# Sliding-window rotary attention gated by an int4 SwiGLU FFN, with residual

A Trainium2 kernel in raw Bass, and a series of changes to it. Each change is traced through the code, then its result is given.

The kernel normalises `x`, transposes it on the tensor engine and keeps it as a high and a low part, `xh` and `xl`, so that each product with it takes three matmuls per 128-row block. A first phase dequantises int4 weights on the vector engine, runs the gated FFN over 11 tiles of hidden units and leaves its SiLU in `gate`. A second phase walks eight key-value groups in two batch halves, with projection, rotary embedding, masked softmax, attention and output projection summed into `acc`. At the end `acc` is multiplied by `gate` and `x` is added. Each engine has its own program, and counting semaphores order every shared SBUF buffer and PSUM bank between them.

## The inputs

The reference program's inputs, by name, type and shape:

~~~text
L0_attn_x: float32 [4, 256, 512]
L0_attn_wq: float32 [512, 4096]
L0_attn_wk: float32 [512, 1024]
L0_attn_wv: float32 [512, 1024]
L0_attn_wo: float32 [4096, 512]
L0_ffn_w1: int32 [5504, 64]
L0_ffn_s1: float32 [11008]
L0_ffn_w2: int32 [5504, 64]
L0_ffn_s2: float32 [11008]
L0_ffn_w3: int32 [5504, 64]
L0_ffn_s3: float32 [11008]
~~~

## The kernel

This version passes the check below.

~~~python
from contextlib import ExitStack
import numpy as np
import concourse.bass as bass
from concourse import mybir
B, SEQ, D = 4, 256, 512
HD, NQ, NKV = 128, 32, 8
GH = NQ // NKV
HALF = HD // 2
F = 1376
GROUP = 64
P = 128
TOK = B * SEQ
NT = TOK // P
DT = D // P
IT = 512
FT = -(-F // P)
FR = F - (FT - 1) * P
PK = D // 2
R2 = F * D // 2 // GROUP // P
EPS = 1e-5
SM = float(HD) ** -0.5
NEG = -3.0e38
RING = 5
CHUNKS = 6 + GH
ALL_W = CHUNKS * NKV
C_COS, C_SIN, C_MASK, C_ID, C_W = 0, SEQ, 2 * SEQ, 2 * SEQ + 3 * P, 2 * SEQ + 4 * P
def build(nc, x, wq, wk, wv, wo, w1, s1, w2, s2, w3, s3, const, out):
    f32, f32r, i32 = mybir.dt.float32, mybir.dt.float32r, mybir.dt.int32
    ALU, ACT = mybir.AluOpType, mybir.ActivationFunctionType
    x_v = x.rearrange("b (t p) d -> p (b t) d", p=P)
    out_v = out.rearrange("b (t p) d -> p (b t) d", p=P)
    wq_v = wq.rearrange("(t p) n -> p t n", p=P)
    wk_v = wk.rearrange("(t p) n -> p t n", p=P)
    wv_v = wv.rearrange("(t p) n -> p t n", p=P)
    w13_v = [w.rearrange("(h r) c -> h (r c)", r=PK // GROUP) for w in (w1, w3)]
    s13_v = [s.rearrange("(h g) -> h g", g=D // GROUP) for s in (s1, s3)]
    w2_v = w2.rearrange("(p r) c -> p (r c)", r=R2)
    s2_v = s2.rearrange("(p g) -> p g", g=2 * R2)
    ctx = ExitStack()
    with ctx:
        def sb(name, shape, dt, at=ctx):
            return at.enter_context(nc.sbuf_tensor(name, shape, dt))
        def sem(name):
            return ctx.enter_context(nc.semaphore(name))
        gate = sb("gate", [P, NT, D], f32)
        cst = sb("cst", [P, C_W], f32)
        cos, sin = cst[:, C_COS:C_COS + SEQ], cst[:, C_SIN:C_SIN + SEQ]
        mask, ident = cst[:, C_MASK:C_MASK + 3 * P], cst[:, C_ID:C_ID + P]
        raw = sb("raw", [P, RING, D], f32)
        xh = sb("xh", [P, DT, TOK], f32r)
        xl = sb("xl", [P, DT, TOK], f32r)
        main = ctx.enter_context(ExitStack())
        ffn = ctx.enter_context(ExitStack())
        packed = sb("packed", [P, 4, 2, PK], i32, ffn)
        s13 = sb("s13", [P, FT, 2, D // GROUP], f32, ffn)
        nib = sb("nib", [P, 2, 2 * PK], i32, ffn)
        W13 = sb("W13", [P, 2, 2, D], f32, ffn)
        W13h = sb("W13h", [P, 2, 2, DT, P], f32r, ffn)
        W13l = sb("W13l", [P, 2, 2, DT, P], f32r, ffn)
        act_h = sb("act_h", [P, 2, IT], f32, ffn)
        NR2 = 11
        packed2 = sb("packed2", [P, 2, NR2 * GROUP], i32, ffn)
        nib2 = sb("nib2", [P, 2, NR2 * GROUP], i32, ffn)
        s2s = sb("s2s", [P, 2 * R2], f32, ffn)
        W2h = sb("W2h", [P, FT, D], f32r, ffn)
        W2l = sb("W2l", [P, FT, D], f32r, ffn)
        stat = sb("stat", [P, NT, 6], f32, ffn)
        mv = sb("mv", [P, NT, 2], f32, ffn)
        std = sb("std", [P, 4, NT], f32, ffn)
        early = ffn.enter_context(ExitStack())
        xn = sb("xn", [P, NT, D], f32, early)
        W2n = sb("W2n", [P, R2, 2, GROUP], f32, early)
        early.close()
        hid_hl = sb("hid_hl", [P, 2, 2, 2, TOK], f32r, ffn)
        hh = [hid_hl[:, s // 2, 0, s % 2, :] for s in range(4)]
        hl = [hid_hl[:, s // 2, 1, s % 2, :] for s in range(4)]
        ffn.close()
        wih = sb("wih", [P, 6, DT, P], f32r, main)
        wil = sb("wil", [P, 6, DT, P], f32r, main)
        woh = sb("woh", [P, GH, D], f32r, main)
        wol = sb("wol", [P, GH, D], f32r, main)
        q = sb("q", [P, 2, GH, IT], f32, main)
        k = sb("k", [P, 2, IT], f32, main)
        vT = sb("vT", [P, IT], f32, main)
        vh = sb("vh", [P, 2, IT // P, HD], f32r, main)
        vl = sb("vl", [P, 2, IT // P, HD], f32r, main)
        swap = sb("swap", [P, 2, IT], f32, main)
        probs = sb("probs", [P, 2 * GH, 3 * P], f32, main)
        mx = sb("mx", [P, 2 * GH, 2], f32, main)
        pace = sb("pace", [P, 2], f32, main)
        nmx = sb("nmx", [P, 2 * GH, 2], f32, main)
        rsum = sb("rsum", [P, 2 * GH, 2], f32, main)
        rinv = sb("rinv", [P, 2 * GH, 2], f32, main)
        ph = sb("ph", [P, 3, GH * P], f32r, main)
        pl = sb("pl", [P, 3, GH * P], f32r, main)
        oh = sb("oh", [P, 4, GH, P], f32r, main)
        ol = sb("ol", [P, 4, GH, P], f32r, main)
        acc = sb("acc", [P, NT, D], f32, main)
        bank = [ctx.enter_context(nc.psum_tensor(f"bank{i}", [P, 512], f32)) for i in range(8)]
        S_B, PJ_B, T_B, O_B = bank[0:2], bank[2:4], bank[4:6], bank[6:8]
        const_in, s13_in, s2_in, out_done = sem("const_in"), sem("s13_in"), sem("s2_in"), sem("out_done")
        x_in = [sem(f"x_in{i}") for i in range(4)]
        w13_in = [sem(f"w13_in{i}") for i in range(4)]
        w2_in = [sem(f"w2_in{i}") for i in range(2)]
        raw_in = [sem(f"raw_in{i}") for i in range(RING)]
        zeroed, stats_done, mv_done, ln_small, std_done = (
            sem("zeroed"), sem("stats_done"), sem("mv_done"), sem("ln_small"), sem("std_done"))
        xn_done, xT_ps, xh_done, xl_done = sem("xn_done"), sem("xT_ps"), sem("xh_done"), sem("xl_done")
        nib_done, W13_done, W13_ps, W13h_done, W13l_done = (
            sem("nib_done"), sem("W13_done"), sem("W13_ps"), sem("W13h_done"), sem("W13l_done"))
        nib2_done, W2_done, W2_ps, W2h_done = sem("nib2_done"), sem("W2_done"), sem("W2_ps"), sem("W2h_done")
        ab_ps, silu_done, h_done, hh_done, hl_done = (
            sem("ab_ps"), sem("silu_done"), sem("h_done"), sem("hh_done"), sem("hl_done"))
        ffn_ps, ffn_read, gate_done = sem("ffn_ps"), sem("ffn_read"), sem("gate_done")
        scores_ps, masked, nmax_done, exp_done, rinv_done, probs_done = (
            sem("scores_ps"), sem("masked"), sem("nmax_done"), sem("exp_done"), sem("rinv_done"),
            sem("probs_done"))
        proj_ps, cos_done, swapped, sin_done, rope_done = (
            sem("proj_ps"), sem("cos_done"), sem("swapped"), sem("sin_done"), sem("rope_done"))
        vT_done, v_ps, vh_done, vl_done = sem("vT_done"), sem("v_ps"), sem("vh_done"), sem("vl_done")
        pT_ps, ph_done, pl_done = sem("pT_ps"), sem("ph_done"), sem("pl_done")
        o_ps, oh_done, ol_done = sem("o_ps"), sem("oh_done"), sem("ol_done")
        y_ps, acc_done = sem("y_ps"), sem("acc_done")
        wh_done, wl_done = sem("wh_done"), sem("wl_done")
        gated, final = sem("gated"), sem("final")
        def wait(eng, s, value):
            if isinstance(value, int) and value <= 0:
                return
            eng.wait_ge(s, value)
        def cnt(per, g, bp, c):
            return 2 * per * g + (per * bp + c)
        def spread(ap, *sizes):
            return ap.to_broadcast(list(sizes))
        block = ctx.enter_context(nc.Block())
        def wo_chunk(g, h):
            return CHUNKS * g + (6 + h)
        def in_chunk(g, c):
            return CHUNKS * g + c
        @block.sync
        def _(sp):
            for i in range(4):
                sp.dma_start(xn[:, 2 * i:2 * i + 2, :], x_v[:, 2 * i:2 * i + 2, :]).then_inc(x_in[i], 16)
                if i == 0:
                    sp.dma_start(cst[:, :], const).then_inc(const_in, 16)
            def load13(t):
                rows = P if t < FT - 1 else FR
                wait(sp, nib_done, t - 3)
                for m in range(2):
                    sp.dma_start(packed[0:rows, t % 4, m, :], w13_v[m][t * P:t * P + rows, :]) \
                        .then_inc(w13_in[t % 4], 16)
            sp.wait_ge(zeroed, 3)
            for m in range(2):
                sp.dma_start(s13[:, 0:FT - 1, m, :],
                             s13_v[m][0:(FT - 1) * P, :].rearrange("(t p) g -> p t g", p=P)).then_inc(s13_in, 16)
                sp.dma_start(s13[0:FR, FT - 1, m, :], s13_v[m][(FT - 1) * P:F, :]).then_inc(s13_in, 16)
            load13(0)
            load13(1)
            sp.dma_start(s2s[:, :], s2_v).then_inc(s2_in, 16)
            for i in range(4):
                r0, r1 = NR2 * i, min(NR2 * i + NR2, R2)
                wait(sp, nib2_done, i - 1)
                sp.dma_start(packed2[:, i % 2, 0:(r1 - r0) * GROUP],
                             w2_v[:, r0 * GROUP:r1 * GROUP]).then_inc(w2_in[i % 2], 16)
                if i < 2:
                    load13(2 + i)
            for t in range(4, FT):
                load13(t)
            def load_in(w, g, c):
                src = (wk_v, wv_v)[c][:, :, bass.ds(g * HD, HD)] if c < 2 else \
                    wq_v[:, :, bass.ds(g * (GH * HD) + (c - 2) * HD, HD)]
                s = w if isinstance(w, int) else c + CHUNKS
                sp.dma_start(raw[:, s % RING, :].rearrange("p (t n) -> p t n", t=DT), src) \
                    .then_inc(raw_in[s % RING], 16)
            for c in range(6):
                wait(sp, wl_done, c - RING + 1)
                load_in(c, 0, c)
            def group_loads(g, last):
                for h in range(GH):
                    wait(sp, wl_done, wo_chunk(g, h) - RING + 1)
                    sp.dma_start(raw[:, (6 + h) % RING, :], wo[bass.ds(g * (GH * HD) + h * HD, HD), :]) \
                        .then_inc(raw_in[(6 + h) % RING], 16)
                if not last:
                    for c in range(6):
                        wait(sp, wl_done, in_chunk(g + 1, c) - RING + 1)
                        load_in(None, g + 1, c)
            group_loads(0, False)
            with sp.Fori(1, NKV - 1) as g:
                group_loads(g, False)
            group_loads(NKV - 1, True)
            for t in range(NT + RING):
                if t < NT:
                    if t < RING:
                        sp.wait_ge(wl_done, ALL_W + t - RING + 1)
                    else:
                        sp.wait_ge(final, t - RING + 1)
                    sp.dma_start(raw[:, (ALL_W + t) % RING, :], x_v[:, t, :]).then_inc(raw_in[(ALL_W + t) % RING], 16)
                if t >= RING:
                    sp.wait_ge(final, t - RING + 1)
                    sp.dma_start(out_v[:, t - RING, :], gate[:, t - RING, :]).then_inc(out_done, 16)
            sp.wait_ge(out_done, 16 * NT)
        @block.gpsimd
        def _(pool):
            def hid_lo(t, s4):
                for half in range(2):
                    pool.wait_ge(hh_done, 2 * t + (half + 1))
                    cols = slice(half * IT, half * IT + IT)
                    nc.gpsimd.tensor_tensor(hl[s4][:, cols], act_h[:, half, :], hh[s4][:, cols].bitcast(f32),
                                            ALU.subtract).then_inc(hl_done, 1)
            for t in range(2):
                hid_lo(t, t)
            with pool.Fori(0, 2) as v:
                for j in range(4):
                    hid_lo(4 * v + (2 + j), (2 + j) % 4)
            hid_lo(FT - 1, (FT - 1) % 4)
            def w_lo(w, slot, hi, lo):
                pool.wait_ge(wh_done, w + 1)
                nc.gpsimd.tensor_tensor(lo, raw[:, slot, :], hi.bitcast(f32), ALU.subtract).then_inc(wl_done, 1)
            def flat(ap):
                return ap.rearrange("p t n -> p (t n)")
            def lo_in(g, c):
                w_lo(in_chunk(g, c), c % RING, flat(wih[:, c]), flat(wil[:, c]))
            def lo_wo(g, h):
                w_lo(wo_chunk(g, h), (6 + h) % RING, woh[:, h, :], wol[:, h, :])
            def sin_part(g, bp, c):
                s = (5 * bp + c) % 2
                pool.wait_ge(swapped, cnt(5, g, bp, c + 1))
                v = swap[:, s, :].rearrange("p (b n) -> p b n", b=2)
                nc.gpsimd.tensor_tensor(v, v, spread(sin.unsqueeze(1), P, 2, SEQ), ALU.mult).then_inc(sin_done, 1)
            pool.wait_ge(gate_done, 1)
            for c in range(6):
                lo_in(0, c)
            for c in range(5):
                sin_part(0, 0, c)
            def step(g, bp, last):
                ng, nbp = (g, 1) if bp == 0 else (g + 1, 0)
                more = not (last and bp == 1)
                w = bp == 0
                nxt = w and not last
                if more:
                    sin_part(ng, nbp, 0)
                if w:
                    lo_wo(g, 0)
                    lo_wo(g, 1)
                if more:
                    sin_part(ng, nbp, 1)
                if w:
                    lo_wo(g, 2)
                    lo_wo(g, 3)
                if nxt:
                    lo_in(g + 1, 0)
                    lo_in(g + 1, 1)
                if more:
                    sin_part(ng, nbp, 2)
                    sin_part(ng, nbp, 3)
                if nxt:
                    lo_in(g + 1, 2)
                    lo_in(g + 1, 3)
                if more:
                    sin_part(ng, nbp, 4)
                if nxt:
                    lo_in(g + 1, 4)
                    lo_in(g + 1, 5)
            def group(g, last=False):
                step(g, 0, last)
                step(g, 1, last)
            group(0)
            with pool.Fori(1, NKV - 1) as g:
                group(g)
            group(NKV - 1, True)
        @block.scalar
        def _(act):
            act.wait_ge(ln_small, 1)
            nc.scalar.activation(std[:, 1, :], std[:, 0, :], ACT.Sqrt).then_inc(std_done, 1)
            for i in range(NT):
                act.wait_ge(xT_ps, i + 1)
                nc.scalar.activation(xh[:, :, i * P:(i + 1) * P],
                                     bank[i % 4][:, :].rearrange("p (t n) -> p t n", t=DT),
                                     ACT.Copy).then_inc(xh_done, 1)
            def w13_hi(t, s2_):
                for m in range(2):
                    act.wait_ge(W13_ps, 2 * t + (m + 1))
                    wait(act, ab_ps, 4 * t - 4)
                    nc.scalar.activation(W13h[:, s2_, m].rearrange("p t n -> p (t n)"), bank[m][:, :],
                                         ACT.Copy).then_inc(W13h_done, 1)
            def hidden(t, u, s4):
                for half in range(2):
                    act.wait_ge(ab_ps, 4 * t + (2 * half + 1))
                    wait(act, hl_done, 2 * t + (half - 1))
                    nc.scalar.activation(act_h[:, half, :], bank[2 + 2 * half][:, :], ACT.Silu) \
                        .then_inc(silu_done, 1)
                for half in range(2):
                    act.wait_ge(h_done, 2 * t + (half + 1))
                    wait(act, ffn_ps, 8 * u - 8)
                    nc.scalar.activation(hh[s4][:, half * IT:half * IT + IT], act_h[:, half, :],
                                         ACT.Copy).then_inc(hh_done, 1)
            def w2_hi(t):
                act.wait_ge(W2_ps, t + 1)
                nc.scalar.activation(W2h[:, t, :].rearrange("h (p j) -> h j p", j=4)[0:(P if t < FT - 1 else FR)],
                                     bank[6 + t % 2][0:(P if t < FT - 1 else FR), :]
                                     .rearrange("h (j p) -> h j p", j=4), ACT.Copy).then_inc(W2h_done, 1)
            w13_hi(0, 0)
            w13_hi(1, 1)
            hidden(0, 0, 0)
            for t in range(6):
                w2_hi(t)
            w13_hi(2, 0)
            hidden(1, 0, 1)
            for t in range(6, FT):
                w2_hi(t)
            with act.Fori(0, 2) as v:
                for j in range(4):
                    w13_hi(4 * v + (3 + j), (3 + j) % 2)
                    hidden(4 * v + (2 + j), 2 * v + (1 + j // 2), (2 + j) % 4)
            hidden(FT - 1, FT // 2, (FT - 1) % 4)
            act.wait_ge(ffn_read, FT + 6 * NT)
            for i in range(2):
                nc.scalar.activation(gate[:, 4 * i:4 * i + 4, :], gate[:, 4 * i:4 * i + 4, :], ACT.Silu) \
                    .then_inc(gate_done, 1)
            def w_hi(slot, use, hi):
                act.wait_ge(raw_in[slot], 16 * use)
                nc.scalar.activation(hi, raw[:, slot, :], ACT.Copy).then_inc(wh_done, 1)
            def hi_in(g, c):
                wait(act, proj_ps, cnt(6, g, -1, c + 1))
                w_hi(c % RING, 2 * g + (c // RING + 1), wih[:, c].rearrange("p t n -> p (t n)"))
            def hi_wo(g, h):
                wait(act, y_ps, 8 * g)
                w_hi((6 + h) % RING, 2 * g + ((6 + h) // RING + 1), woh[:, h, :])
            def halves(g, bp, c):
                a = 5 * bp + c
                act.wait_ge(proj_ps, cnt(6, g, bp, (c + 2 if c else 1)))
                wait(act, rope_done, cnt(5, g, bp, c - 1))
                src = PJ_B[(c + 1 if c else 0) % 2]
                nc.scalar.activation(swap[0:HALF, a % 2, :], src[HALF:P, :], ACT.Copy)
                nc.scalar.activation(swap[HALF:P, a % 2, :], src[0:HALF, :], ACT.Copy).then_inc(swapped, 1)
            def v_out(g, bp):
                act.wait_ge(proj_ps, cnt(6, g, bp, 2))
                wait(act, v_ps, cnt(1, g, bp, 0))
                nc.scalar.activation(vT[:, :], PJ_B[1][:, :], ACT.Copy).then_inc(vT_done, 1)
            def v_hi(g, bp, t_bank):
                act.wait_ge(v_ps, cnt(1, g, bp, 1))
                wait(act, o_ps, cnt(4, g, bp, -4))
                nc.scalar.activation(vh[:, bp].rearrange("p t n -> p (t n)"), t_bank[:, :],
                                     ACT.Copy).then_inc(vh_done, 1)
            def exps(g, bp, b, h):
                s = 4 * b + h
                act.wait_ge(nmax_done, cnt(8, g, bp, s + 1))
                for i, (c0, c1) in enumerate(((0, P), (P, 3 * P))):
                    e = nc.scalar.activation(probs[:, s, c0:c1], probs[:, s, c0:c1], ACT.Exp,
                                             bias=nmx[:, s, i:i + 1], scale=SM, accum_out=rsum[:, s, i:i + 1])
                e.then_inc(exp_done, 1)
            def p_hi(g, bp, b, r):
                j = 4 * b + r
                act.wait_ge(pT_ps, cnt(6, g, bp, 3 * b + r + 1))
                wait(act, o_ps, cnt(4, g, bp, 2 * b))
                nc.scalar.activation(ph[:, r, :], T_B[(7 * bp + j) % 2][:, :], ACT.Copy).then_inc(ph_done, 1)
            def o_hi(g, bp, j):
                act.wait_ge(o_ps, cnt(4, g, bp, j + 1))
                wait(act, y_ps, cnt(4, g, bp, j - 3))
                nc.scalar.activation(oh[:, j].rearrange("p h n -> p (h n)"), O_B[j % 2][:, :],
                                     ACT.Copy).then_inc(oh_done, 1)
            for c in range(6):
                hi_in(0, c)
            halves(0, 0, 0)
            v_out(0, 0)
            halves(0, 0, 1)
            v_hi(0, 0, T_B[1])
            for c in range(2, 5):
                halves(0, 0, c)
            def step(g, bp, last):
                ng, nbp = (g, 1) if bp == 0 else (g + 1, 0)
                more = not (last and bp == 1)
                w = bp == 0
                nxt = w and not last
                for h in range(GH):
                    exps(g, bp, 0, h)
                if more:
                    halves(ng, nbp, 0)
                    v_out(ng, nbp)
                if w:
                    hi_wo(g, 0)
                    hi_wo(g, 1)
                for r in range(3):
                    p_hi(g, bp, 0, r)
                if more:
                    halves(ng, nbp, 1)
                if w:
                    hi_wo(g, 2)
                    hi_wo(g, 3)
                if more:
                    v_hi(ng, nbp, T_B[(7 * bp + 3) % 2])
                o_hi(g, bp, 0)
                o_hi(g, bp, 1)
                if nxt:
                    hi_in(g + 1, 0)
                    hi_in(g + 1, 1)
                for h in range(GH):
                    exps(g, bp, 1, h)
                if more:
                    halves(ng, nbp, 2)
                    halves(ng, nbp, 3)
                if nxt:
                    hi_in(g + 1, 2)
                    hi_in(g + 1, 3)
                for r in range(3):
                    p_hi(g, bp, 1, r)
                if more:
                    halves(ng, nbp, 4)
                o_hi(g, bp, 2)
                o_hi(g, bp, 3)
                if nxt:
                    hi_in(g + 1, 4)
                    hi_in(g + 1, 5)
            def group(g, last=False):
                step(g, 0, last)
                step(g, 1, last)
            group(0)
            with act.Fori(1, NKV - 1) as g:
                group(g)
            group(NKV - 1, True)
        @block.vector
        def _(dve):
            nc.vector.memset(gate[:, :, :], 0.0).then_inc(zeroed, 1)
            nc.vector.memset(s13[:, FT - 1, :, :], 0.0).then_inc(zeroed, 1)
            nc.vector.memset(packed[:, (FT - 1) % 4, :, :], 0).then_inc(zeroed, 1)
            nc.vector.memset(W2h[FR:P, FT - 1, :].bitcast(f32), 0.0).then_inc(zeroed, 1)
            nc.vector.memset(W2l[FR:P, FT - 1, :].bitcast(f32), 0.0).then_inc(zeroed, 1)
            for i in range(NT):
                dve.wait_ge(x_in[i // 2], 16)
                nc.vector.bn_stats(stat[:, i, :], xn[:, i, :]).then_inc(stats_done, 1)
            for i in range(NT):
                dve.wait_ge(stats_done, i + 1)
                nc.vector.bn_aggr(mv[:, i, :], stat[:, i, :]).then_inc(mv_done, 1)
            dve.wait_ge(mv_done, NT)
            nc.vector.tensor_scalar(std[:, 0, :], mv[:, :, 1], EPS, None, ALU.add).then_inc(ln_small, 1)
            dve.wait_ge(std_done, 1)
            nc.vector.reciprocal(std[:, 2, :], std[:, 1, :]).then_inc(ln_small, 1)
            dve.wait_ge(ln_small, 2)
            nc.vector.tensor_tensor(std[:, 3, :], std[:, 2, :], std[:, 2, :], ALU.mult).then_inc(ln_small, 1)
            dve.wait_ge(ln_small, 3)
            nc.vector.tensor_tensor(std[:, 1, :], std[:, 3, :], std[:, 0, :], ALU.mult).then_inc(ln_small, 1)
            dve.wait_ge(ln_small, 4)
            nc.vector.tensor_scalar(std[:, 3, :], std[:, 1, :], -0.5, 1.5, ALU.mult, ALU.add).then_inc(ln_small, 1)
            dve.wait_ge(ln_small, 5)
            nc.vector.tensor_tensor(std[:, 1, :], std[:, 3, :], std[:, 2, :], ALU.mult).then_inc(ln_small, 1)
            dve.wait_ge(ln_small, 6)
            for i in range(NT):
                nc.vector.tensor_scalar(xn[:, i, :], xn[:, i, :], mv[:, i, 0:1], std[:, 1, i:i + 1],
                                        ALU.subtract, ALU.mult).then_inc(xn_done, 1)
            def x_lo(i):
                dve.wait_ge(xh_done, i + 1)
                cols = slice(i * P, (i + 1) * P)
                nc.vector.tensor_tensor(xl[:, :, cols], bank[i % 4][:, :].rearrange("p (t n) -> p t n", t=DT),
                                        xh[:, :, cols].bitcast(f32), ALU.subtract).then_inc(xl_done, 1)
            def dequant13(t, s4, use):
                dve.wait_ge(w13_in[s4], 32 * use)
                wait(dve, W13_done, t)
                src = packed[:, s4].rearrange("p m c -> p (m c)")
                nc.vector.tensor_scalar(nib[:, 0, :], src, 4, None, ALU.arith_shift_right)
                nc.vector.tensor_scalar(nib[:, 1, :], src, 15, 8, ALU.bitwise_and, ALU.bitwise_xor) \
                    .then_inc(nib_done, 1)
                dve.wait_ge(nib_done, t + 1)
                wait(dve, W13_ps, 2 * t - 2)
                n = [nib[:, i, :].rearrange("p (g c) -> p g c", c=GROUP) for i in range(2)]
                sc = s13[:, bass.ds(t, 1), :, :].rearrange("p o m (g n) -> p n (o m g)", n=2)
                o = W13[:, s4 % 2].rearrange("p m (g n c) -> p n (m g) c", n=2, c=GROUP)
                GS = 2 * DT
                nc.vector.tensor_tensor(o[:, 0], n[0], spread(sc[:, 0].unsqueeze(2), P, GS, GROUP), ALU.mult)
                nc.vector.scalar_tensor_tensor(out=o[:, 1], in0=n[1], scalar=-8.0,
                                               in1=spread(sc[:, 1].unsqueeze(2), P, GS, GROUP),
                                               op0=ALU.add, op1=ALU.mult).then_inc(W13_done, 1)
            def w13_lo(t, s2_):
                for m in range(2):
                    dve.wait_ge(W13h_done, 2 * t + (m + 1))
                    nc.vector.tensor_tensor(W13l[:, s2_, m].rearrange("p t n -> p (t n)"), bank[m][:, :],
                                            W13h[:, s2_, m].rearrange("p t n -> p (t n)").bitcast(f32),
                                            ALU.subtract).then_inc(W13l_done, 1)
            def hid(t):
                for half in range(2):
                    dve.wait_ge(silu_done, 2 * t + (half + 1))
                    dve.wait_ge(ab_ps, 4 * t + (2 * half + 2))
                    nc.vector.tensor_tensor(act_h[:, half, :], act_h[:, half, :], bank[3 + 2 * half][:, :],
                                            ALU.mult).then_inc(h_done, 1)
            def dequant2(i):
                r0, r1 = NR2 * i, min(NR2 * i + NR2, R2)
                n = r1 - r0
                dve.wait_ge(w2_in[i % 2], 16 * (i // 2 + 1))
                wait(dve, W2_done, i)
                src = packed2[:, i % 2, 0:n * GROUP]
                nc.vector.tensor_scalar(nib2[:, 0, 0:n * GROUP], src, 4, None, ALU.arith_shift_right)
                nc.vector.tensor_scalar(nib2[:, 1, 0:n * GROUP], src, 15, 8, ALU.bitwise_and,
                                        ALU.bitwise_xor).then_inc(nib2_done, 1)
                dve.wait_ge(nib2_done, i + 1)
                nb = [nib2[:, a, 0:n * GROUP].rearrange("p (r c) -> p r c", c=GROUP) for a in range(2)]
                sc = s2s[:, 2 * r0:2 * r1].rearrange("p (r n) -> p n r", n=2)
                nc.vector.tensor_tensor(W2n[:, r0:r1, 0, :], nb[0], spread(sc[:, 0].unsqueeze(2), P, n, GROUP),
                                        ALU.mult)
                nc.vector.scalar_tensor_tensor(out=W2n[:, r0:r1, 1, :], in0=nb[1], scalar=-8.0,
                                               in1=spread(sc[:, 1].unsqueeze(2), P, n, GROUP),
                                               op0=ALU.add, op1=ALU.mult).then_inc(W2_done, 1)
            def w2_lo(t):
                rows = P if t < FT - 1 else FR
                dve.wait_ge(W2h_done, t + 1)
                perm = "h (p j) -> h j p"
                nc.vector.tensor_tensor(W2l[:, t, :].rearrange(perm, j=4)[0:rows],
                                        bank[6 + t % 2][0:rows, :].rearrange("h (j p) -> h j p", j=4),
                                        W2h[:, t, :].bitcast(f32).rearrange(perm, j=4)[0:rows],
                                        ALU.subtract).then_inc(ffn_read, 1)
            def ffn_add(u):
                for i in range(NT):
                    dve.wait_ge(ffn_ps, 8 * u + (i + 1))
                    wait(dve, ffn_read, 8 * u + (FT + i - 7))
                    nc.vector.tensor_tensor(gate[:, i, :], gate[:, i, :], bank[6 + (FT + i) % 2][:, :],
                                            ALU.add).then_inc(ffn_read, 1)
            dve.wait_ge(s13_in, 64)
            dve.wait_ge(zeroed, 5)
            dequant13(0, 0, 1)
            for i in range(4):
                x_lo(i)
            dequant13(1, 1, 1)
            for i in range(4, NT):
                x_lo(i)
            w13_lo(0, 0)
            w13_lo(1, 1)
            dve.wait_ge(s2_in, 16)
            for i in range(4):
                dequant2(i)
            hid(0)
            dequant13(2, 2, 1)
            for t in range(6):
                w2_lo(t)
            w13_lo(2, 0)
            hid(1)
            dequant13(3, 3, 1)
            for t in range(6, FT):
                w2_lo(t)
            for t in range(2, FT - 1):
                w13_lo(t + 1, (t + 1) % 2)
                if t + 2 < FT:
                    dequant13(t + 2, (t + 2) % 4, (t + 2) // 4 + 1)
                hid(t)
                if t % 2:
                    ffn_add(t // 2 - 1)
            hid(FT - 1)
            ffn_add(FT // 2 - 1)
            ffn_add(FT // 2)
            dve.wait_ge(gate_done, 1)
            nc.vector.memset(acc[:, :, :], 0.0).then_inc(zeroed, 1)
            def cos_part(g, bp, c):
                dve.wait_ge(swapped, cnt(5, g, bp, c + 1))
                wait(dve, scores_ps, cnt(8, g, bp, -8))
                dst = q[:, bp, c - 1, :] if c else k[:, bp, :]
                nc.vector.tensor_tensor(dst.rearrange("p (b n) -> p b n", b=2),
                                        PJ_B[(c + 1 if c else 0) % 2][:, :].rearrange("p (b n) -> p b n", b=2),
                                        spread(cos.unsqueeze(1), P, 2, SEQ), ALU.mult).then_inc(cos_done, 1)
            def rotate(g, bp, c):
                dve.wait_ge(sin_done, cnt(5, g, bp, c + 1))
                dve.wait_ge(cos_done, cnt(5, g, bp, c + 1))
                dst = q[:, bp, c - 1, :] if c else k[:, bp, :]
                nc.vector.tensor_tensor(dst, dst, swap[:, (5 * bp + c) % 2, :], ALU.add).then_inc(rope_done, 1)
            def negate(g, bp, b, h):
                s = 4 * b + h
                dve.wait_ge(masked, cnt(8, g, bp, s + 1))
                nc.vector.tensor_scalar(nmx[:, s, :], mx[:, s, :], -SM, None, ALU.mult).then_inc(nmax_done, 1)
            def masking(g, bp, b):
                wait(dve, pT_ps, cnt(6, g, bp, 3 * b - 3))
                for h in range(GH):
                    s = 4 * b + h
                    dve.wait_ge(scores_ps, cnt(8, g, bp, s + 1))
                    if h:
                        negate(g, bp, b, h - 1)
                    else:
                        nc.vector.memset(pace[:, b:b + 1], 0.0)
                    for i, (c0, c1) in enumerate(((0, P), (P, 3 * P))):
                        m = nc.vector.tensor_tensor_reduce(
                            out=probs[:, s, c0:c1], in0=S_B[s % 2][:, c0:c1], in1=mask[:, c0:c1], scale=1.0,
                            scalar=NEG, op0=ALU.add, op1=ALU.max, accum_out=mx[:, s, i:i + 1])
                    m.then_inc(masked, 1)
                negate(g, bp, b, GH - 1)
            def normalise(g, bp, b, h):
                s = 4 * b + h
                dve.wait_ge(exp_done, cnt(8, g, bp, s + 1))
                nc.vector.reciprocal(rinv[:, s, :], rsum[:, s, :]).then_inc(rinv_done, 1)
                dve.wait_ge(rinv_done, cnt(8, g, bp, s + 1))
                for i, (c0, c1) in enumerate(((0, P), (P, 3 * P))):
                    m = nc.vector.tensor_scalar(probs[:, s, c0:c1], probs[:, s, c0:c1], rinv[:, s, i:i + 1], None,
                                                ALU.mult)
                m.then_inc(probs_done, 1)
            def p_lo(g, bp, b, r):
                dve.wait_ge(ph_done, cnt(6, g, bp, 3 * b + r + 1))
                nc.vector.tensor_tensor(pl[:, r, :], T_B[(7 * bp + 4 * b + r) % 2][:, :], ph[:, r, :].bitcast(f32),
                                        ALU.subtract).then_inc(pl_done, 1)
            def v_lo(g, bp, t_bank):
                dve.wait_ge(vh_done, cnt(1, g, bp, 1))
                nc.vector.tensor_tensor(vl[:, bp].rearrange("p t n -> p (t n)"), t_bank[:, :],
                                        vh[:, bp].rearrange("p t n -> p (t n)").bitcast(f32),
                                        ALU.subtract).then_inc(vl_done, 1)
            def o_lo(g, bp, j):
                dve.wait_ge(oh_done, cnt(4, g, bp, j + 1))
                nc.vector.tensor_tensor(ol[:, j].rearrange("p h n -> p (h n)"), O_B[j % 2][:, :],
                                        oh[:, j].rearrange("p h n -> p (h n)").bitcast(f32),
                                        ALU.subtract).then_inc(ol_done, 1)
            def accumulate(g, bp, t):
                dve.wait_ge(y_ps, cnt(4, g, bp, t + 1))
                wait(dve, acc_done, cnt(4, g, bp, t - 7))
                a = acc[:, 4 * bp + t, :]
                nc.vector.tensor_tensor(a, a, O_B[t % 2][:, :], ALU.add).then_inc(acc_done, 1)
            cos_part(0, 0, 0)
            cos_part(0, 0, 1)
            rotate(0, 0, 0)
            v_lo(0, 0, T_B[1])
            cos_part(0, 0, 2)
            rotate(0, 0, 1)
            cos_part(0, 0, 3)
            rotate(0, 0, 2)
            cos_part(0, 0, 4)
            rotate(0, 0, 3)
            rotate(0, 0, 4)
            dve.wait_ge(zeroed, 6)
            dve.wait_ge(const_in, 16)
            def step(g, bp, last):
                ng, nbp = (g, 1) if bp == 0 else (g + 1, 0)
                more = not (last and bp == 1)
                masking(g, bp, 0)
                if more:
                    cos_part(ng, nbp, 0)
                normalise(g, bp, 0, 0)
                normalise(g, bp, 0, 1)
                if more:
                    rotate(ng, nbp, 0)
                normalise(g, bp, 0, 2)
                normalise(g, bp, 0, 3)
                for r in range(3):
                    p_lo(g, bp, 0, r)
                if more:
                    cos_part(ng, nbp, 1)
                    v_lo(ng, nbp, T_B[(7 * bp + 3) % 2])
                o_lo(g, bp, 0)
                o_lo(g, bp, 1)
                if more:
                    rotate(ng, nbp, 1)
                masking(g, bp, 1)
                if more:
                    cos_part(ng, nbp, 2)
                    cos_part(ng, nbp, 3)
                    rotate(ng, nbp, 2)
                for h in range(GH):
                    normalise(g, bp, 1, h)
                if more:
                    rotate(ng, nbp, 3)
                for r in range(3):
                    p_lo(g, bp, 1, r)
                if more:
                    cos_part(ng, nbp, 4)
                o_lo(g, bp, 2)
                o_lo(g, bp, 3)
                if more:
                    rotate(ng, nbp, 4)
                for t in range(4):
                    accumulate(g, bp, t)
            def group(g, last=False):
                step(g, 0, last)
                step(g, 1, last)
            group(0)
            with dve.Fori(1, NKV - 1) as g:
                group(g)
            group(NKV - 1, True)
            for t in range(NT):
                dve.wait_ge(acc_done, 8 * (NKV - 1) + t + 1)
                dve.wait_ge(gate_done, 2)
                nc.vector.tensor_tensor(acc[:, t, :], acc[:, t, :], gate[:, t, :], ALU.mult).then_inc(gated, 1)
                dve.wait_ge(gated, t + 1)
                w = ALL_W + t
                dve.wait_ge(raw_in[w % RING], 16 * (w // RING + 1))
                nc.vector.tensor_tensor(gate[:, t, :], acc[:, t, :], raw[:, w % RING, :], ALU.add).then_inc(final, 1)
        @block.tensor
        def _(pe):
            def three(out_, pairs):
                n = len(pairs)
                for i, (sh, sl, mh, ml) in enumerate(pairs):
                    nc.tensor.matmul(out_, sh, mh, start=(i == 0), stop=False)
                    nc.tensor.matmul(out_, sh, ml, start=False, stop=False)
                    m = nc.tensor.matmul(out_, sl, mh, start=False, stop=(i == n - 1))
                return m
            pe.wait_ge(const_in, 16)
            for i in range(NT):
                pe.wait_ge(xn_done, i + 1)
                wait(pe, xl_done, i - 3)
                for d in range(DT):
                    m = nc.tensor.transpose(bank[i % 4][:, d * P:(d + 1) * P], xn[:, i, d * P:(d + 1) * P], ident)
                m.then_inc(xT_ps, 1)
            def w13_turn(t, s2_):
                pe.wait_ge(W13_done, t + 1)
                for m in range(2):
                    wait(pe, W13l_done, 2 * t + (m - 1))
                    for d in range(DT):
                        i = nc.tensor.transpose(bank[m][:, d * P:(d + 1) * P],
                                                W13[:, s2_, m, d * P:(d + 1) * P], ident)
                    i.then_inc(W13_ps, 1)
            def w13_mult(t, s2_):
                for half in range(2):
                    wait(pe, h_done, 2 * t + (half - 1))
                    cols = slice(half * IT, half * IT + IT)
                    for m in range(2):
                        pe.wait_ge(W13l_done, 2 * t + (m + 1))
                        three(bank[2 + 2 * half + m][:, :],
                              [(W13h[:, s2_, m, d, :], W13l[:, s2_, m, d, :], xh[:, d, cols], xl[:, d, cols])
                               for d in range(DT)]).then_inc(ab_ps, 1)
            def w2_turn(t):
                rows = P if t < FT - 1 else FR
                wait(pe, ffn_read, t - 1)
                W2f = W2n[:, :, :, :].rearrange("p r n c -> p (r n c)")
                for j in range(4):
                    i = nc.tensor.transpose(bank[6 + t % 2][0:rows, j * P:(j + 1) * P],
                                            W2f[:, j * F + t * P:j * F + t * P + rows], ident)
                i.then_inc(W2_ps, 1)
            def w2_mult(u, pair):
                for i in range(NT):
                    if i == 0:
                        pe.wait_ge(hl_done, 4 * u + 2 * len(pair))
                    wait(pe, ffn_read, 8 * u + (FT + i - 1))
                    cols = slice(i * P, (i + 1) * P)
                    three(bank[6 + (FT + i) % 2][:, :],
                          [(hh[s][:, cols], hl[s][:, cols],
                            W2h[:, bass.ds(2 * u + e, 1), :].rearrange("p o d -> p (o d)"),
                            W2l[:, bass.ds(2 * u + e, 1), :].rearrange("p o d -> p (o d)"))
                           for e, s in enumerate(pair)]).then_inc(ffn_ps, 1)
            w13_wait = True
            pe.wait_ge(xl_done, NT)
            w13_turn(0, 0)
            w13_turn(1, 1)
            w13_mult(0, 0)
            pe.wait_ge(W2_done, 4)
            for t in range(6):
                w2_turn(t)
            w13_turn(2, 0)
            w13_mult(1, 1)
            for t in range(6, FT):
                w2_turn(t)
            with pe.Fori(0, 2) as v:
                for j in range(4):
                    w13_turn(4 * v + (3 + j), (3 + j) % 2)
                    w13_mult(4 * v + (2 + j), (2 + j) % 2)
                    if j % 2:
                        w2_mult(2 * v + j // 2, (0, 1) if j == 1 else (2, 3))
            w13_mult(FT - 1, (FT - 1) % 2)
            w2_mult(FT // 2 - 1, (0, 1))
            w2_mult(FT // 2, (2,))
            def project(g, bp, c):
                if bp == 0:
                    pe.wait_ge(wl_done, in_chunk(g, c) + 1)
                if c == 3:
                    wait(pe, vT_done, cnt(1, g, bp, 1))
                else:
                    r = {0: -1, 1: 0, 2: 1, 4: 2, 5: 3}[c]
                    wait(pe, cos_done, cnt(5, g, bp, r))
                cols = slice(bp * IT, bp * IT + IT)
                three(PJ_B[c % 2][:, :],
                      [(wih[:, c, d, :], wil[:, c, d, :], xh[:, d, cols], xl[:, d, cols])
                       for d in range(DT)]).then_inc(proj_ps, 1)
            def v_turn(g, bp, t_bank):
                pe.wait_ge(vT_done, cnt(1, g, bp, 1))
                for t in range(IT // P):
                    i = nc.tensor.transpose(t_bank[:, t * P:(t + 1) * P], vT[:, t * P:(t + 1) * P], ident)
                i.then_inc(v_ps, 1)
            def scores(g, bp, b, h):
                s = 4 * b + h
                if b == 0:
                    pe.wait_ge(rope_done, cnt(5, g, bp, h + 2))
                wait(pe, masked, cnt(8, g, bp, s - 1))
                c = b * SEQ
                nc.tensor.matmul(S_B[s % 2][:, 0:P], q[:, bp, h, c:c + P], k[:, bp, c:c + P], start=True, stop=True)
                nc.tensor.matmul(S_B[s % 2][:, P:3 * P], q[:, bp, h, c + P:c + SEQ], k[:, bp, c:c + SEQ],
                                 start=True, stop=True).then_inc(scores_ps, 1)
            def p_turn(g, bp, b, r, last):
                j = 4 * b + r
                if r == 0:
                    pe.wait_ge(probs_done, cnt(8, g, bp, 4 * b + 4))
                if j == 5:
                    if last:
                        pe.wait_ge(pl_done, cnt(6, g, bp, 2))
                    else:
                        pe.wait_ge(vl_done, cnt(1, g, bp, 2))
                else:
                    wait(pe, pl_done, cnt(6, g, bp, {0: -1, 1: 0, 2: 1, 4: 3, 6: 4}[j]))
                    if j == 1:
                        pe.wait_ge(vl_done, cnt(1, g, bp, 1))
                for h in range(GH):
                    i = nc.tensor.transpose(T_B[(7 * bp + j) % 2][:, h * P:(h + 1) * P],
                                            probs[:, 4 * b + h, r * P:(r + 1) * P], ident)
                i.then_inc(pT_ps, 1)
            def attend(g, bp, b):
                pe.wait_ge(vl_done, cnt(1, g, bp, 1))
                for t in range(2):
                    j = 2 * b + t
                    if b == 0:
                        wait(pe, acc_done, cnt(4, g, bp, t - 1))
                    else:
                        pe.wait_ge(ol_done, cnt(4, g, bp, t + 1))
                    blocks = ((0, 0),) if t == 0 else ((1, 0), (2, 1))
                    pe.wait_ge(pl_done, cnt(6, g, bp, 3 * b + (1 if t == 0 else 3)))
                    three(O_B[j % 2][:, :], [(vh[:, bp, 2 * b + kt, :], vl[:, bp, 2 * b + kt, :],
                                              ph[:, r, :], pl[:, r, :]) for r, kt in blocks]).then_inc(o_ps, 1)
            def out_project(g, bp, t):
                pe.wait_ge(ol_done, cnt(4, g, bp, t + 1 if t > 1 else t + 3))
                if t > 1:
                    pe.wait_ge(acc_done, cnt(4, g, bp, t - 1))
                if bp == 0 and t == 0:
                    pe.wait_ge(wl_done, wo_chunk(g, GH - 1) + 1)
                three(O_B[t % 2][:, :], [(oh[:, t, h, :], ol[:, t, h, :], woh[:, h, :], wol[:, h, :])
                                         for h in range(GH)]).then_inc(y_ps, 1)
            pe.wait_ge(gate_done, 1)
            pe.wait_ge(ffn_read, FT + 6 * NT)
            project(0, 0, 0)
            project(0, 0, 1)
            project(0, 0, 2)
            v_turn(0, 0, T_B[1])
            for c in range(3, 6):
                project(0, 0, c)
            def step(g, bp, last):
                ng, nbp = (g, 1) if bp == 0 else (g + 1, 0)
                more = not (last and bp == 1)
                for h in range(GH):
                    scores(g, bp, 0, h)
                if more:
                    project(ng, nbp, 0)
                    project(ng, nbp, 1)
                for r in range(3):
                    p_turn(g, bp, 0, r, not more)
                if more:
                    project(ng, nbp, 2)
                    pe.wait_ge(pl_done, cnt(6, g, bp, 2))
                    v_turn(ng, nbp, T_B[(7 * bp + 3) % 2])
                attend(g, bp, 0)
                for h in range(GH):
                    scores(g, bp, 1, h)
                if more:
                    project(ng, nbp, 3)
                    project(ng, nbp, 4)
                for r in range(3):
                    p_turn(g, bp, 1, r, not more)
                if more:
                    project(ng, nbp, 5)
                attend(g, bp, 1)
                for t in range(4):
                    out_project(g, bp, t)
            def group(g, last=False):
                step(g, 0, last)
                step(g, 1, last)
            group(0)
            with pe.Fori(1, NKV - 1) as g:
                group(g)
            group(NKV - 1, True)
def constants():
    inv = (np.float32(10000.0) ** (-np.arange(HALF, dtype=np.float32) / np.float32(HALF))).astype(np.float32)
    ang = np.arange(SEQ, dtype=np.float32)[None, :] * inv[:, None]
    cos, sin = np.cos(ang), np.sin(ang)
    c = np.zeros((P, C_W), np.float32)
    c[:, C_COS:C_COS + SEQ] = np.concatenate([cos, cos])
    c[:, C_SIN:C_SIN + SEQ] = np.concatenate([-sin, sin])
    i, j = np.arange(P)[:, None], np.arange(P)[None, :]
    for n, ok in enumerate((j <= i, j > i, j <= i)):
        c[:, C_MASK + n * P:C_MASK + (n + 1) * P] = np.where(ok, 0.0, NEG)
    c[:, C_ID:C_ID + P] = np.eye(P)
    return c
_INS = ["L0_attn_x", "L0_attn_wq", "L0_attn_wk", "L0_attn_wv", "L0_attn_wo",
        "L0_ffn_w1", "L0_ffn_s1", "L0_ffn_w2", "L0_ffn_s2", "L0_ffn_w3", "L0_ffn_s3"]
def kernel(**inputs):
    import numpy as _np
    import concourse.bacc as _bacc
    from concourse import mybir as _mybir
    from concourse.bass_utils import run_bass_kernel_spmd as _run
    nc = _bacc.Bacc("TRN2", target_bir_lowering=False, num_devices=1)
    arrays, args = {}, []
    for name, a in [(n, inputs[n]) for n in _INS] + [("constants", constants())]:
        a = _np.ascontiguousarray(a)
        arrays[f"in_{name}"] = a
        args.append(nc.dram_tensor(f"in_{name}", a.shape, _mybir.dt.from_np(a.dtype), kind="ExternalInput").ap())
    args.append(nc.dram_tensor("out_0", (B, SEQ, D), _mybir.dt.float32, kind="ExternalOutput").ap())
    build(nc, *args)
    r = _run(nc, [arrays], core_ids=[0])
    return r.results[0]["out_0"]
~~~

## The check

Each version is built for the chip and then run in the instruction-level simulator with its race detector on. The run must end, and the outputs must be finite and agree with the reference within bounds. A version can fail by a data race (a PSUM bank conflict among them), a semaphore race, a deadlock, NaN or inf, wrong values, a read of memory that it has not written, or a refusal by the build. The simulator fills memory that was never written with NaN and refuses most reads of bytes that still belong to an earlier tile.

## Change 1, to the kernel above

~~~diff
--- before.py
+++ after.py
@@ -290,7 +290,8 @@
                         .then_inc(silu_done, 1)
                 for half in range(2):
                     act.wait_ge(h_done, 2 * t + (half + 1))
-                    wait(act, ffn_ps, 8 * u - 8)
+                    if not isinstance(u, int) or u:
+                        act.wait_ge(ffn_read, 8 * u + (FT - 8))
                     nc.scalar.activation(hh[s4][:, half * IT:half * IT + IT], act_h[:, half, :],
                                          ACT.Copy).then_inc(hh_done, 1)
             def w2_hi(t):
@@ -724,7 +725,6 @@
                             W2h[:, bass.ds(2 * u + e, 1), :].rearrange("p o d -> p (o d)"),
                             W2l[:, bass.ds(2 * u + e, 1), :].rearrange("p o d -> p (o d)"))
                            for e, s in enumerate(pair)]).then_inc(ffn_ps, 1)
-            w13_wait = True
             pe.wait_ge(xl_done, NT)
             w13_turn(0, 0)
             w13_turn(1, 1)
~~~

In `hidden`, the wait before the `hh` write moves from `ffn_ps` to `ffn_read` at `8 * u + (FT - 8)`, skipped for a literal zero `u`, and the assignment `w13_wait` goes. Two things are to be checked: whether that `ffn_read` count implies `w2_mult` has finished reading the overwritten `hh` slot, and whether `ffn_add` can reach it without depending on the `hh_done` increments held behind it.

`hidden` for tile t writes slot t % 4 with u = t // 2, and the slot's earlier contents were read by `w2_mult` for u - 2. Only the vector engine raises `ffn_read`: 11 times in `w2_lo`, then 8 times per `ffn_add`. The count `8 * u + (FT - 8)` equals 11 + 8(u - 1), so `ffn_add(u - 2)` is complete. Its last add waited for `ffn_ps` at 8(u - 1), which the final matmul of `w2_mult(u - 2)` raises. Those reads are over. At u = 1 the count is 11 and slots 2 and 3 have had no `w2_mult` reader.

The vector engine runs `ffn_add(u - 2)` in its iteration t = 2u - 1, ahead of `hid(2u)`, whose `h_done` the same write already needs. `w2_mult(u - 2)` asks for `hl_done` at 4u - 4, which needs `hh_done` only through tile 2u - 3; the held writes are tiles 2u and 2u + 1. At u = 1, `w2_lo(10)` precedes `hid(2)`, and `w2_hi(10)` precedes the scalar loop. Literal u = 0 emits no wait, so the first two tiles hold nothing back.

Verdict: it passes the check.

Result: the version passed the check.

## Change 2, to the kernel above

~~~diff
--- before.py
+++ after.py
@@ -616,7 +616,6 @@
             rotate(0, 0, 3)
             rotate(0, 0, 4)
             dve.wait_ge(zeroed, 6)
-            dve.wait_ge(const_in, 16)
             def step(g, bp, last):
                 ng, nbp = (g, 1) if bp == 0 else (g + 1, 0)
                 more = not (last and bp == 1)
~~~

The vector engine no longer waits on `const_in` before its first `step`. Two things are to be checked: whether `masking` reads `mask` only after the `cst` load has landed, through the tensor engine's `const_in` wait and `scores_ps`, and whether the reads of `cos` in the opening `cos_part` calls are ordered after that same load.

`cst` is filled once, by `sp.dma_start(cst[:, :], const).then_inc(const_in, 16)`, and nothing writes it afterwards. The Trainium skill's page "DMA: Bandwidth & Descriptors" states that the full 16 means all data has landed. The tensor engine opens with `pe.wait_ge(const_in, 16)`, so every matmul it issues follows the load. `masking` reads `mask` in `tensor_tensor_reduce` only after `dve.wait_ge(scores_ps, cnt(8, g, bp, s + 1))`, first at count 1. The second matmul in `scores` raises that count. The chain from load to `const_in` to matmul to `scores_ps` orders the read.

The opening `cos_part` calls stand above the deleted line, so it never guarded them. `cos_part(0, 0, 0)` waits for `swapped` at 1. The second activation of `halves(0, 0, 0)` raises it, after `act.wait_ge(proj_ps, ...)` at 1, which a matmul of `project(0, 0, 0)` raises behind the `const_in` wait. For c from 1 to 4 the same path runs through `swapped` at c + 1 and `proj_ps` at c + 2. Every vector read of `cst` therefore follows its load.

Verdict: it passes the check.

Result: the version passed the check.

## Change 3, to the kernel above

~~~diff
--- before.py
+++ after.py
@@ -148,7 +148,7 @@
                 for m in range(2):
                     sp.dma_start(packed[0:rows, t % 4, m, :], w13_v[m][t * P:t * P + rows, :]) \
                         .then_inc(w13_in[t % 4], 16)
-            sp.wait_ge(zeroed, 3)
+            sp.wait_ge(zeroed, 2)
             for m in range(2):
                 sp.dma_start(s13[:, 0:FT - 1, m, :],
                              s13_v[m][0:(FT - 1) * P, :].rearrange("(t p) g -> p t g", p=P)).then_inc(s13_in, 16)
~~~

The sync engine's wait before the `s13` loads asks for `zeroed` at 2 instead of 3. Two things are to be checked: whether the memset of `s13[:, FT - 1, :, :]` is complete before the DMA into `s13[0:FR, FT - 1, m, :]` starts, and whether the memset of `packed[:, (FT - 1) % 4, :, :]` is complete before `load13` first writes that slot.

The vector engine's first three instructions are memsets of `gate`, `s13[:, FT - 1, :, :]` and `packed[:, (FT - 1) % 4, :, :]`, each adding 1 to `zeroed`. The Trainium skill's page "PSUM — Partial Sum Buffer" calls the VectorE queue strict FIFO, so a count of 2 stands for the first two memsets. `sp.wait_ge(zeroed, 2)` still holds the DMA into `s13[0:FR, FT - 1, m, :]` behind the memset of those bytes.

The `packed` memset is the third increment, and (FT - 1) % 4 is 10 % 4 = 2. The first load into slot 2 is `load13(2)`, called in the `packed2` loop at i = 0. Its `wait(sp, nib_done, t - 3)` has the value -1, and `wait` emits nothing for a value at or below zero. Between the `zeroed` wait and that call, `load13(0)`, `load13(1)` and `wait(sp, nib2_done, i - 1)` carry -3, -2 and -1, so they emit no wait either.

The DMA of `w1` tile 2 and the memset thus write the same bytes of `packed` with no order between them. This is a data race, and zeros landing second would erase that weight tile.

Verdict: it fails with a data race.

Result: the version failed with a data race.

~~~text
RaceCondition: Single-core race (core 0)
WRITE(packed) without proper synchronization with prior op WRITE(packed) which is DVE instruction #3, but this WRITE is only synchronized with DVE instructions through #2. The current op is SDMA packets on HWDGE queue of SP (qSPDynamicHW) engines 0,1,2,3,4,5,6,7,8,9,10,11,12,13,14,15 (#15 on engine 0).
Prior Instruction I-1467 : DVE Memset out=[dt.int32@packed_set+1024:[[2048, 128], [1, 512]]] mode=Const constant=0  update:S[zeroed]++1
Current Instruction I-68 :  SP DMACopy out=[dt.int32@packed_set+1024:[[2048, 128], [1, 256]]] in=[dt.int32@in_L0_ffn_w1_set+65536:[[256, 128], [1, 256]]] queue=qSPDynamicHW mode=Copy oob_is_err=True cce_op=AluOpType.bypass single_packet=False ant_dge_precooked=True  update:S[w13_in2]+=16
~~~
